# Mixture stage: LayerNorm application moved from the vector engine to the scalar engine, attention normalisation moved to GpSimd, and unit slots re-timed

A Trainium2 kernel in raw Bass, reviewed for correctness before it was run.

## The reference

~~~python
import numpy as np
import jax
import jax.numpy as jnp
def _softmax(x, axis=-1):
    return jax.nn.softmax(x, axis=axis)
def _gelu(x):
    return jax.nn.gelu(x, approximate=True)
def _silu(x):
    return jax.nn.silu(x)
def _sigmoid(x):
    return jax.nn.sigmoid(x)
def _layernorm(x, axis=-1, eps=1e-05):
    m = jnp.mean(x, axis=axis, keepdims=True)
    v = jnp.var(x, axis=axis, keepdims=True)
    return (x - m) / jnp.sqrt(v + eps)
def _scatter_add(tgt, idx, src, axis=0):
    return tgt.at[idx].add(src)
def _segment_sum(src, seg, n):
    return jax.ops.segment_sum(src, seg, n)
kernel_name = 'mk_seq_preln_d2_jaxref_r4_8c9ef9'
def setup_inputs(seed: int=0):
    np.random.seed(seed)
    _w = jnp.asarray
    def _L0_attn_setup():
        import jax, jax.numpy as jnp
        import numpy as np
        B, L, D, H = (2, 512, 256, 16)
        Dh = D // H
        key = jax.random.key(seed)
        kx, kq, kk, kv, ko = jax.random.split(key, 5)
        scale = 1.0 / np.sqrt(D)
        return {'x': jax.random.normal(kx, (B, L, D), dtype=jnp.float32), 'Wq': jax.random.normal(kq, (D, H, Dh), dtype=jnp.float32) * scale, 'Wk': jax.random.normal(kk, (D, H, Dh), dtype=jnp.float32) * scale, 'Wv': jax.random.normal(kv, (D, H, Dh), dtype=jnp.float32) * scale, 'Wout': jax.random.normal(ko, (H, Dh, D), dtype=jnp.float32) * (1.0 / np.sqrt(D))}
    _L0_attn_in = _L0_attn_setup()
    def _L0_ffn_setup():
        import jax, jax.numpy as jnp
        import numpy as np
        B, S, D, O, E, K = (4, 512, 256, 256, 8, 2)
        key = jax.random.key(seed)
        ks = jax.random.split(key, 5)
        scale_in = 1.0 / np.sqrt(D)
        x = jax.random.normal(ks[0], (B, S, D), dtype=jnp.float32)
        gate_w = jax.random.uniform(ks[1], (E, D), jnp.float32, -scale_in, scale_in)
        gate_b = jax.random.uniform(ks[2], (E,), jnp.float32, -scale_in, scale_in)
        expert_w = jax.random.uniform(ks[3], (E, D, O), jnp.float32, -scale_in, scale_in)
        expert_b = jax.random.uniform(ks[4], (E, O), jnp.float32, -scale_in, scale_in)
        return {'x': x, 'gate_w': gate_w, 'gate_b': gate_b, 'expert_w': expert_w, 'expert_b': expert_b}
    _L0_ffn_in = _L0_ffn_setup()
    def _L1_attn_setup():
        import jax, jax.numpy as jnp
        import numpy as np
        EMBED_DIM = 256
        NUM_HEADS = 16
        HEAD_DIM = EMBED_DIM // NUM_HEADS
        NUM_LANDMARKS = 64
        REG = 1e-06
        BATCH = 2
        SEQ = 2048
        def _sq_dists(X, L):
            Xn = jnp.sum(X * X, axis=-1, keepdims=True)
            Ln = jnp.sum(L * L, axis=-1, keepdims=True)
            XL = jnp.einsum('bhnd,bhkd->bhnk', X, L)
            return jnp.maximum(Xn + jnp.swapaxes(Ln, -2, -1) - 2.0 * XL, 0.0)
        key = jax.random.key(seed)
        ks = jax.random.split(key, 10)
        s = 0.02
        inp = {'query': jax.random.normal(ks[0], (BATCH, SEQ, EMBED_DIM), dtype=jnp.float32), 'Wq': jax.random.normal(ks[1], (EMBED_DIM, EMBED_DIM), dtype=jnp.float32) * s, 'bq': jnp.zeros((EMBED_DIM,), jnp.float32), 'Wk': jax.random.normal(ks[2], (EMBED_DIM, EMBED_DIM), dtype=jnp.float32) * s, 'bk': jnp.zeros((EMBED_DIM,), jnp.float32), 'Wv': jax.random.normal(ks[3], (EMBED_DIM, EMBED_DIM), dtype=jnp.float32) * s, 'bv': jnp.zeros((EMBED_DIM,), jnp.float32), 'Wo': jax.random.normal(ks[4], (EMBED_DIM, EMBED_DIM), dtype=jnp.float32) * s, 'bo': jnp.zeros((EMBED_DIM,), jnp.float32), 'temperature': jnp.asarray(float(HEAD_DIM), jnp.float32), 'landmark_idx': jnp.arange(NUM_LANDMARKS, dtype=jnp.int32) * (SEQ // NUM_LANDMARKS)}
        return inp
    _L1_attn_in = _L1_attn_setup()
    def _L1_ffn_setup():
        import jax, jax.numpy as jnp
        import numpy as np
        key = jax.random.key(seed)
        kx, kw = jax.random.split(key)
        x = jax.random.normal(kx, (32, 1024, 256), dtype=jnp.float32)
        weight = jax.random.normal(kw, (256, 256), dtype=jnp.float32) * 0.01
        return {'x': x, 'weight': weight}
    _L1_ffn_in = _L1_ffn_setup()
    _d = {'L0_attn_x': _L0_attn_in['x'], 'L0_attn_Wq': _L0_attn_in['Wq'], 'L0_attn_Wk': _L0_attn_in['Wk'], 'L0_attn_Wv': _L0_attn_in['Wv'], 'L0_attn_Wout': _L0_attn_in['Wout'], 'L0_ffn_gate_w': _L0_ffn_in['gate_w'], 'L0_ffn_gate_b': _L0_ffn_in['gate_b'], 'L0_ffn_expert_w': _L0_ffn_in['expert_w'], 'L0_ffn_expert_b': _L0_ffn_in['expert_b'], 'L1_attn_Wq': _L1_attn_in['Wq'], 'L1_attn_bq': _L1_attn_in['bq'], 'L1_attn_Wk': _L1_attn_in['Wk'], 'L1_attn_bk': _L1_attn_in['bk'], 'L1_attn_Wv': _L1_attn_in['Wv'], 'L1_attn_bv': _L1_attn_in['bv'], 'L1_attn_Wo': _L1_attn_in['Wo'], 'L1_attn_bo': _L1_attn_in['bo'], 'L1_attn_temperature': _L1_attn_in['temperature'], 'L1_attn_landmark_idx': _L1_attn_in['landmark_idx'], 'L1_ffn_weight': _L1_ffn_in['weight']}
    _x0 = _d['L0_attn_x']
    _d['L0_attn_x'] = jax.random.normal(jax.random.fold_in(jax.random.key(seed), 1), (1, 4096, 256), dtype=_x0.dtype)
    del _x0
    return _d
def reference(L0_attn_x, L0_attn_Wq, L0_attn_Wk, L0_attn_Wv, L0_attn_Wout, L0_ffn_gate_w, L0_ffn_gate_b, L0_ffn_expert_w, L0_ffn_expert_b, L1_attn_Wq, L1_attn_bq, L1_attn_Wk, L1_attn_bk, L1_attn_Wv, L1_attn_bv, L1_attn_Wo, L1_attn_bo, L1_attn_temperature, L1_attn_landmark_idx, L1_ffn_weight):
    def _L0_attn_ref(x, Wq, Wk, Wv, Wout):
        import jax, jax.numpy as jnp
        import numpy as np
        B, L, D, H = (2, 512, 256, 16)
        Dh = D // H
        q = jnp.einsum('bld,dhe->blhe', x, Wq)
        k = jnp.einsum('bld,dhe->blhe', x, Wk)
        v = jnp.einsum('bld,dhe->blhe', x, Wv)
        a = jnp.einsum('bqhd,bkhd->bhqk', q, k) / Dh ** 0.5
        Lq = x.shape[1]
        mask = jnp.tril(jnp.ones((1, 1, Lq, Lq), dtype=jnp.bool_))
        NEG_INF = jnp.finfo(jnp.float32).min
        a = jnp.where(mask, a, NEG_INF)
        a = jax.nn.softmax(a, axis=-1)
        o = jnp.einsum('bhqk,bkhd->bqhd', a, v)
        return jnp.einsum('blhe,hed->bld', o, Wout)
    def _L0_ffn_ref(x, gate_w, gate_b, expert_w, expert_b):
        import jax, jax.numpy as jnp
        import numpy as np
        B, S, D, O, E, K = (4, 512, 256, 256, 8, 2)
        logits = jnp.einsum('bsd,ed->bse', x, gate_w) + gate_b
        if K < E:
            topv, topi = jax.lax.top_k(logits, K)
            keep = jax.nn.one_hot(topi, E, dtype=jnp.float32).sum(axis=-2)
            logits = jnp.where(keep > 0, logits, -jnp.inf)
        gate_score = jax.nn.softmax(logits, axis=-1)
        expert_out = jnp.einsum('bsd,edo->bseo', x, expert_w) + expert_b
        out = jnp.einsum('bseo,bse->bso', expert_out, gate_score)
        return out
    def _L1_attn_ref(query, Wq, bq, Wk, bk, Wv, bv, Wo, bo, temperature, landmark_idx):
        import jax, jax.numpy as jnp
        import numpy as np
        EMBED_DIM = 256
        NUM_HEADS = 16
        HEAD_DIM = EMBED_DIM // NUM_HEADS
        NUM_LANDMARKS = 64
        REG = 1e-06
        BATCH = 2
        SEQ = 2048
        def _sq_dists(X, L):
            Xn = jnp.sum(X * X, axis=-1, keepdims=True)
            Ln = jnp.sum(L * L, axis=-1, keepdims=True)
            XL = jnp.einsum('bhnd,bhkd->bhnk', X, L)
            return jnp.maximum(Xn + jnp.swapaxes(Ln, -2, -1) - 2.0 * XL, 0.0)
        b, n, _ = query.shape
        Q = (query @ Wq.T + bq).reshape(b, n, NUM_HEADS, HEAD_DIM).transpose(0, 2, 1, 3)
        K = (query @ Wk.T + bk).reshape(b, n, NUM_HEADS, HEAD_DIM).transpose(0, 2, 1, 3)
        V = (query @ Wv.T + bv).reshape(b, n, NUM_HEADS, HEAD_DIM).transpose(0, 2, 1, 3)
        landmarks = K[:, :, landmark_idx, :]
        C_Q = _sq_dists(Q, landmarks)
        C_K = _sq_dists(K, landmarks)
        W_sq = C_K[:, :, landmark_idx, :]
        Phi_Q = jnp.exp(-C_Q / temperature)
        Phi_K = jnp.exp(-C_K / temperature)
        W_kernel = jnp.exp(-W_sq / temperature) + REG * jnp.eye(NUM_LANDMARKS, dtype=query.dtype)
        Z = jnp.einsum('bhnk,bhnd->bhkd', Phi_K, V)
        Y = jnp.linalg.solve(W_kernel, Z)
        out_unnorm = jnp.einsum('bhnk,bhkd->bhnd', Phi_Q, Y)
        Phi_K_sum = jnp.sum(Phi_K, axis=-2)[..., None]
        norm = jnp.einsum('bhnk,bhko->bhno', Phi_Q, jnp.linalg.solve(W_kernel, Phi_K_sum))
        norm = jnp.maximum(norm, 1e-10)
        out = out_unnorm / norm
        out = out.transpose(0, 2, 1, 3).reshape(b, n, EMBED_DIM)
        return out @ Wo.T + bo
    def _L1_ffn_ref(x, weight):
        import jax, jax.numpy as jnp
        import numpy as np
        b_weight = jnp.sign(weight)
        return jnp.einsum('bsi,oi->bso', x, b_weight)
    x = L0_attn_x
    x = x + _L0_attn_ref(_layernorm(x, axis=-1), L0_attn_Wq, L0_attn_Wk, L0_attn_Wv, L0_attn_Wout)
    x = x + _L0_ffn_ref(_layernorm(x, axis=-1), L0_ffn_gate_w, L0_ffn_gate_b, L0_ffn_expert_w, L0_ffn_expert_b)
    x = x + _L1_attn_ref(_layernorm(x, axis=-1), L1_attn_Wq, L1_attn_bq, L1_attn_Wk, L1_attn_bk, L1_attn_Wv, L1_attn_bv, L1_attn_Wo, L1_attn_bo, L1_attn_temperature, L1_attn_landmark_idx)
    x = x + _L1_ffn_ref(_layernorm(x, axis=-1), L1_ffn_weight)
    return x
_drawn_inputs = setup_inputs
def setup_inputs(seed=0):
    import zlib
    import numpy as np
    out = dict(_drawn_inputs(seed))
    spreads = {'L1_attn_bq': (0.0, 0.8),
     'L1_attn_bk': (0.0, 0.8),
     'L1_attn_bv': (0.0, 0.285),
     'L1_attn_bo': (0.0, 0.1)}
    factors = {'L1_attn_Wq': 8.0, 'L1_attn_Wk': 8.0, 'L1_attn_Wv': 8.0}
    for name, (base, spread) in spreads.items():
        noise = np.random.default_rng([zlib.crc32(name.encode()), seed]).standard_normal(out[name].shape)
        drawn = base * np.exp(spread * noise) if base else spread * noise
        out[name] = jnp.asarray(drawn.astype(out[name].dtype))
    for name, factor in factors.items():
        out[name] = (out[name] * factor).astype(out[name].dtype)
    return out
~~~

## The kernel before

This version passed the check below.

Parts that the change does not touch are left out, as marked.

~~~python
from contextlib import ExitStack
import concourse.bass as bass
from concourse import mybir
F32 = mybir.dt.float32
BF16 = mybir.dt.bfloat16
I32 = mybir.dt.int32
ALU = mybir.AluOpType
ACT = mybir.ActivationFunctionType
AX = mybir.AxisListType.X
P = 128
N = 4096
D = 256
DC = D // P
H = 16
DH = D // H
T = 512
NT = N // T
SUB = T // P
G = 4
NG = H // G
E = 8
TOP = 2
M = 64
PAIRS = H // 2
LN_EPS = 1e-5
REG = 1e-6
NORM_MIN = 1e-10
MASKED = -3.0e38
def stage_sems(ctx, nc, stage, names):
    return {n: ctx.enter_context(nc.semaphore(f"{stage}_{n}")) for n in names}
# ... lines 31 to 36 left out
LOOP_SEMS = 54
# ... lines 38 to 48 left out
def bc(ap, axis, shape):
    return ap.unsqueeze(axis).broadcast_to(shape)
def ln_stats(dve, ch, x, st, mv, s_var):
    for s in range(SUB):
        ch.step(dve.bn_stats(st[:, s, :], x[:, s, :]))
    ch.wait()
    for s in range(SUB):
        dve.bn_aggr(mv[:, s, :], st[:, s, :]).then_inc(s_var, 1)
def ln_rstd(pool, ch, mv, rstd, neghalf, s_var, n_var, s_rstd):
    pool.wait_ge(s_var, n_var)
    ch.link(pool.tensor_scalar(rstd[:, :], mv[:, :, 1], LN_EPS, None, ALU.add))
    pool.tensor_tensor(rstd[:, :], rstd[:, :], neghalf[:, 0:SUB], ALU.pow).then_inc(s_rstd, 1)
def ln_apply(dve, x, xn, mv, rstd, s_rstd, n_rstd, s_xn):
    dve.wait_ge(s_rstd, n_rstd)
    for s in range(SUB):
        dve.tensor_scalar(xn[:, s, :], x[:, s, :], mv[:, s, 0:1], rstd[:, s:s + 1],
                          ALU.subtract, ALU.mult).then_inc(s_xn, 1)
def transpose_tile(pe, ps, bank, xn, ident, s_xn, n_xn, s_ps):
    for s in range(SUB):
        pe.wait_ge(s_xn, n_xn + s + 1)
        for c in range(DC):
            last = pe.transpose(ps[:, bank + c, s * P:(s + 1) * P], xn[:, s, c * P:(c + 1) * P], ident[:, :])
    last.then_inc(s_ps, 1)
def setup(nc, io, k, ps):
    names = ["w_in", "sgn_in", "gate_in", "small_in", "pool", "dve", "id_ok", "tr_ps", "tr_sb", "sgn"]
    with ExitStack() as ctx:
        sem = stage_sems(ctx, nc, "setup", names)
        raw = ctx.enter_context(nc.sbuf_tensor("raw", [P, 5, DC, D], F32))
        sgn = ctx.enter_context(nc.sbuf_tensor("sgn", [P, DC, D], F32))
        neg = ctx.enter_context(nc.sbuf_tensor("neg", [P, DC, D], F32))
        graw = ctx.enter_context(nc.sbuf_tensor("graw", [E, D], F32))
        zeros = ctx.enter_context(nc.sbuf_tensor("zeros", [P, 8, P], F32))
        idx = ctx.enter_context(nc.sbuf_tensor("idx", [P, M], I32))
        under = ctx.enter_context(nc.sbuf_tensor("under", [P, M], F32))
        m8 = ctx.enter_context(nc.sbuf_tensor("m8", [P, 8], F32))
        i8 = ctx.enter_context(nc.sbuf_tensor("i8", [P, 8, 8], F32))
        weights = [("L1_attn_Wq", k.wq1), ("L1_attn_Wk", k.wk1), ("L1_attn_Wv", k.wv1), ("L1_attn_Wo", k.wo1),
                   ("L1_ffn_weight", k.wf)]
        with nc.Block() as block:
# ... lines 88 to 164 left out
            def _(dve):
# ... lines 166 to 169 left out
                ch.wait()
                dve.tensor_tensor(sgn[:], sgn[:], neg[:], ALU.subtract).then_inc(sem["sgn"], 1)
                for i, (_, dst) in enumerate(weights):
                    dve.wait_ge(sem["tr_ps"], i + 1)
# ... lines 174 to 189 left out
def project(nc, io, k, ps, scr):
    XP, QP, VP = 0, 2, 6
    names = ["x_in", "dve", "pool", "var", "rstd", "xn", "xt_ps", "xt", "qk_ps", "v_ps", "p1", "rest", "p2", "p3", "v", "out"]
    with ExitStack() as ctx:
        sb = lambda n, shape, dt=F32: ctx.enter_context(nc.sbuf_tensor(n, shape, dt))
# ... lines 195 to 217 left out
        def step(i, start, products):
            with nc.Block() as block:
                @block.sync
                def _(sp):
                    if start:
                        sp.dma_start(x[:], io["L0_attn_x"].rearrange("o (i s p) d -> (o i) p s d", s=SUB, p=P)[i + 1]).then_inc(sem["x_in"], 16)
                    if products:
                        for a, dst in ((0, scr.q), (1, scr.k)):
                            for n, made in enumerate(("p1", "p2", "p3")):
                                sp.wait_ge(sem[made], 2 * (a + 1))
                                sp.dma_start(dst.rearrange("a (c p) (i n) -> i a p c n", c=DC, n=T)[i, n],
                                             part[:, a, n]).then_inc(sem["out"], 16)
                        sp.wait_ge(sem["v"], 1)
                        sp.dma_start(scr.v.rearrange("(i s p) n -> i p s n", s=SUB, p=P)[i],
# ... lines 232 to 234 left out
                def _(dve):
                    ch = Chain(dve, sem["dve"])
                    def remainder(o):
                        a, c = o // DC, o % DC
                        dve.wait_ge(sem["p1"], o + 1)
                        dve.scalar_tensor_tensor(out=rest[:, o, :], in0=ps[:, QP + o, :], scalar=scale[a], in1=part[:, a, 0, c, :],
                                                 op0=ALU.mult, op1=ALU.subtract).then_inc(sem["rest"], 1)
                    if products:
                        remainder(0)
# ... lines 244 to 254 left out
                def _(pool):
                    ch = Chain(pool, sem["pool"])
                    for o in range(4):
                        if products:
                            a, c = o // DC, o % DC
                            pool.wait_ge(sem["p2"], o + 1)
                            pool.tensor_tensor(part[:, a, 2, c, :], rest[:, o, :], part[:, a, 1, c, :], ALU.subtract).then_inc(sem["p3"], 1)
                        if start and o == 1:
                            ln_rstd(pool, ch, mv, rstd, k.neghalf, sem["var"], SUB, sem["rstd"])
# ... lines 264 to 280 left out
                def _(act):
                    def second(o):
                        a, c = o // DC, o % DC
                        act.wait_ge(sem["rest"], o + 1)
                        act.activation(part[:, a, 1, c, :], rest[:, o, :], ACT.Copy).then_inc(sem["p2"], 1)
                    if products:
                        for o in range(4):
                            a, c = o // DC, o % DC
                            act.wait_ge(sem["qk_ps"], o + 1)
                            act.activation(part[:, a, 0, c, :], ps[:, QP + o, :], ACT.Copy, scale=scale[a]).then_inc(sem["p1"], 1)
                            if o:
                                second(o - 1)
# ... lines 293 to 304 left out
TILES = [7, 0, 2, 6, 3, 1, 5, 4]
QSLOTS = 8
KROWS = 6 * DH
SROWS = KROWS + 2
QPARTS = (0, 0, 1, 1, 0, 2)
KPARTS = (0, 1, 0, 1, 2, 0)
MAXSLOTS = 3
OSLOTS = 4
AHEAD = 4
LEAD = 1
def tile(n):
    return TILES[n % len(TILES)]
def attend_schedule(first, end):
    HOP, ROWS_IN, LOAD, COPY = 0.15, 2.5, 2.5, 0.6
# ... lines 319 to 387 left out
def attend(nc, io, k, ps, scr):
    NTL = len(TILES)
# ... lines 390 to 392 left out
    LT = max(TILES[:LEAD]) + 1
    def off(n, c):
        return max(0, c - SUB * TILES[n]) * P
    names = [f"k_in{i}" for i in range(NT)] + [f"v_in{i}" for i in range(NT)] + [f"q_in{n}" for n in range(NTL)] + \
            [f"rows_in{n}" for n in range(NTL)] + [f"stored{n}" for n in range(NTL)] + \
            ["lead_in", "scores", "probs", "summed", "max_ps", "max_used", "neg_max", "turned", "out_sb", "dve", "ones"]
    with ExitStack() as ctx:
        sb = lambda n, shape, dt=F32: ctx.enter_context(nc.sbuf_tensor(n, shape, dt))
# ... lines 401 to 413 left out
        AV, RING = 4, 5
        def group(g, steps, first, end):
# ... lines 416 to 418 left out
            with nc.Block() as block:
# ... lines 420 to 566 left out
                def _(dve):
                    ch = Chain(dve, sem["dve"])
                    for i, u in enumerate(ring):
# ... lines 570 to 573 left out
                        if u[0] == "m":
# ... lines 575 to 578 left out
                            if (s, b, j) == (SUB - 1, t, G - 1):
# ... lines 580 to 585 left out
                                dve.scalar_tensor_tensor(out=cb[:, n % 2, :, :, 1], in0=nms, scalar=-1.0, in1=cb[:, n % 2, :, :, 0],
                                                         op0=ALU.mult, op1=ALU.subtract).then_inc(sem["neg_max"], 1)
                                dve.wait_ge(sem["neg_max"], n - first + 1)
                        else:
# ... lines 590 to 593 left out
                            dve.engine_nop().then_inc(sem["max_used"], 1)
                @block.gpsimd
                def _(pool):
                    if not whole:
                        pool.memset(kb[KROWS:SROWS, :, :], 1.0).then_inc(sem["ones"], 1)
                        pool.wait_ge(sem["ones"], 1)
            nc.all_engine_barrier(sems_to_clear=cleared(sem))
        lead_only = [st for st in attend_schedule(LEAD, NTL + LEAD) if st[0] in "mt" and st[1] >= NTL]
        group(-1, lead_only, NTL, NTL + LEAD)
        with nc.Fori(0, NG - 1) as g:
            group(g, attend_schedule(LEAD, NTL + LEAD), LEAD, NTL + LEAD)
        group(NG - 1, attend_schedule(LEAD, NTL), LEAD, NTL)
FINISH_NORM, FINISH_APPLY, START_SCALE, START_ADD, START_APPLY, START_GATE, START_PICK, START_BIAS = 0, 1, 2, 4, 6, 9, 11, 13
def mix(nc, io, k, ps, scr):
    XP, TP, EP, LP = 0, 2, 4, 7
    EBANKS = 3
    UNITS = SUB * E // 2
    names = ["x_in", "o_in", "den_in", "dve", "pool", "on", "o_ps", "var", "rstd", "xn", "tn_ps", "tn", "gl_ps", "expo",
             "expd", "gate", "gt_ps", "gt", "bias_ps", "e_ps", "e_used", "now", "x1_now", "gate_now", "f_var", "f_rstd", "f_xn",
             "f_ps", "f_out", "hot", "l_ps"]
    with ExitStack() as ctx:
        sb = lambda n, shape, dt=F32: ctx.enter_context(nc.sbuf_tensor(n, shape, dt))
        wsem = stage_sems(ctx, nc, "mixw", ["in_", "zero", "lrow", "lt_ps", "lt", "den", "inv", "stored"])
        sem = loop_sems(k.loop_sems, names)
        wout, we, eb = sb("w_out", [P, DC, D]), sb("w_e", [P, DC, E, D]), sb("e_bias", [E, D])
        o, den = sb("o_c", [P, DC, T]), sb("den_c", [P, DC, T])
        x = sb("x_c", [P, SUB, D])
        x1, xt, gate = sb("x1_c", [P, SUB, D]), sb("xt_c", [P, DC, T]), sb("gate", [P, SUB, E])
        x1n, xtn, gaten = sb("x1_next", [P, SUB, D]), sb("xt_next", [P, DC, T]), sb("gate_next", [P, SUB, E])
        xn, fn = sb("xn_c", [P, SUB, D]), sb("fn_c", [P, SUB, D])
        st, mv, rstd = sb("st_c", [P, SUB, 6]), sb("mv_c", [P, SUB, 2]), sb("rstd_c", [P, SUB])
        fst, fmv, frstd = sb("fst_c", [P, SUB, 6]), sb("fmv_c", [P, SUB, 2]), sb("frstd_c", [P, SUB])
        lg, gm, gs = sb("lg", [P, SUB, E]), sb("gm", [P, SUB]), sb("gs", [P, SUB])
        more, ties = sb("more", [P, SUB, E, E]), sb("ties", [P, SUB, E, E])
        rank, ex = sb("rank", [P, SUB, E]), sb("ex", [P, SUB, E])
        gt = sb("gt", [E, T])
        hot, tok = sb("hot", [P, SUB, M]), k.tok
        lx = sb("lx", [M, D])
        inv = sb("inv_den", [P, T])
        with nc.Block() as block:
            @block.sync
            def _(sp):
                for i in range(NT):
                    sp.dma_start(inv[i * H:(i + 1) * H, :], scr.o.rearrange("(h r) n -> r h n", h=H)[DH][:, i * T:(i + 1) * T])\
                      .then_inc(wsem["den"], 16)
                sp.dma_start(wout[:], io["L0_attn_Wout"].rearrange("(c h) e n -> (h e) c n", c=DC)).then_inc(wsem["in_"], 16)
                for e in range(E):
# ... lines 641 to 647 left out
            def _(dve):
                dve.wait_ge(wsem["den"], 16 * NT)
                dve.reciprocal(inv[:], inv[:]).then_inc(wsem["inv"], 1)
                dve.memset(hot[:], 0.0).then_inc(wsem["zero"], 1)
            @block.tensor
            def _(pe):
                pe.wait_ge(wsem["zero"], 1)
                pe.matmul(ps[0:M, LP, 0:D], hot[:, 0, :], hot[:].rearrange("p s m -> p (s m)"), start=True, stop=True).then_inc(wsem["lrow"], 1)
                pe.wait_ge(wsem["lrow"], 1)
        def half(ap, bank, s):
            return ap[:, bank + s // 2, (s % 2) * D:(s % 2 + 1) * D]
        def step(i, start, experts, finish):
            with nc.Block() as block:
                @block.sync
                def _(sp):
                    if start:
                        ov = scr.o.rearrange("(c h two e) (i n) -> i two c h e n", c=DC, two=2, e=DH, n=T)
                        rv = scr.r.rearrange("i (c h) n -> i c h n", c=DC)
                        for c in range(DC):
                            sp.dma_start(den[:, c], bc(rv[i + 1, c], 1, [H // DC, DH, T])).then_inc(sem["den_in"], 16)
                            sp.dma_start(o[:, c], ov[i + 1, 0, c]).then_inc(sem["o_in"], 16)
                        sp.dma_start(x[:], io["L0_attn_x"].rearrange("o (i s p) d -> (o i) p s d", s=SUB, p=P)[i + 1]).then_inc(sem["x_in"], 16)
                @block.tensor
                def _(pe):
                    def project_out():
                        pe.wait_ge(sem["on"], 1)
                        for s in range(SUB):
                            for c in range(DC):
                                mm = pe.matmul(half(ps, XP, s), o[:, c, s * P:(s + 1) * P], wout[:, c, :], start=(c == 0), stop=(c == DC - 1))
                            mm.then_inc(sem["o_ps"], 1)
                    def gate_logits():
                        pe.wait_ge(sem["tn"], 1)
                        for s in range(SUB):
                            for c in range(DC):
                                mm = pe.matmul(ps[:, XP, s * E:(s + 1) * E], xtn[:, c, s * P:(s + 1) * P], k.gate_w[:, c, :],
                                               start=(c == 0), stop=(c == DC - 1))
                        mm.then_inc(sem["gl_ps"], 1)
                    def gate_rows():
                        pe.wait_ge(sem["gate"], 1)
                        for s in range(SUB):
# ... lines 688 to 694 left out
                    def landmark_rows():
                        pe.wait_ge(sem["hot"], 1)
                        for s in range(SUB):
                            mm = pe.matmul(ps[0:M, LP, 0:D], hot[:, s, :], fn[:, s, :], start=False, stop=True, skip_group_check=True)
                        mm.then_inc(sem["l_ps"], 1)
                    for n in range(UNITS):
                        if experts:
                            s, e = n // (E // 2), 2 * (n % (E // 2))
                            if n % (E // 2) == 0:
                                pe.wait_ge(sem["now"], s + 1)
                            if n >= EBANKS:
                                pe.wait_ge(sem["e_used"], n - EBANKS + 1)
                            for c in range(DC):
                                mm = pe.matmul(ps[:, EP + n % EBANKS, :], xt[:, c, s * P:(s + 1) * P],
                                               we[:, c, e:e + 2, :].rearrange("p e n -> p (e n)"), start=(c == 0), stop=(c == DC - 1))
                            mm.then_inc(sem["e_ps"], 1)
                        if finish and n == FINISH_APPLY + 2:
                            transpose_tile(pe, ps, TP, fn, k.ident, sem["f_xn"], 0, sem["f_ps"])
                            landmark_rows()
                        if start and n == START_SCALE + 1:
                            project_out()
                        if start and n == START_APPLY + 1:
                            if finish:
                                pe.wait_ge(sem["f_out"], 1)
                            transpose_tile(pe, ps, TP, xn, k.ident, sem["xn"], 0, sem["tn_ps"])
                        if start and n == START_APPLY + 2:
                            gate_logits()
                        if start and n == START_PICK + 1:
                            gate_rows()
                        if start and n == START_PICK + 2:
                            gated_biases()
                @block.vector
                def _(dve):
                    ch = Chain(dve, sem["dve"])
                    def gate_ranks():
                        full = [P, SUB, E, E]
                        dve.wait_ge(sem["gl_ps"], 1)
                        ch.link(dve.tensor_tensor(lg[:], ps[:, XP, 0:SUB * E].rearrange("p (s e) -> p s e", s=SUB),
                                                  bc(k.gate_b[:, :], 1, [P, SUB, E]), ALU.add))
                        ch.step(dve.tensor_reduce(gm[:], lg[:], AX, ALU.max))
                        ch.step(dve.tensor_tensor(more[:], bc(lg[:], 2, full), bc(lg[:], 3, full), ALU.is_gt))
                        ch.step(dve.tensor_tensor(ties[:], bc(lg[:], 2, full), bc(lg[:], 3, full), ALU.is_equal))
                        ch.wait()
                        dve.tensor_tensor(lg[:], lg[:], bc(gm[:], 2, [P, SUB, E]), ALU.subtract).then_inc(sem["expd"], 1)
                        ch.link(dve.tensor_tensor(ties[:], ties[:], bc(k.before[:], 1, full), ALU.mult))
                        ch.step(dve.tensor_tensor(more[:], more[:], ties[:], ALU.add))
                    def gate_weights():
# ... lines 742 to 746 left out
                        ch.link(dve.reciprocal(gs[:], gs[:]))
                        dve.tensor_tensor(gaten[:], gaten[:], bc(gs[:], 2, [P, SUB, E]), ALU.mult).then_inc(sem["gate"], 1)
                    if experts:
                        dve.tensor_copy(gate[:], gaten[:]).then_inc(sem["gate_now"], 1)
                    for n in range(UNITS):
                        if experts:
# ... lines 753 to 760 left out
                                                             in1=(x1n if n == 0 else x1)[:, s, :], op0=ALU.mult, op1=ALU.add))
                            to = k.x2[:, bass.ds(i * SUB + s, 1), :].rearrange("p o d -> p (o d)") if e == E - 2 else x1[:, s, :]
                            dve.scalar_tensor_tensor(out=to, in0=bank[:, D:2 * D], scalar=gate[:, s, e + 1:e + 2],
                                                     in1=x1[:, s, :], op0=ALU.mult, op1=ALU.add).then_inc(sem["e_used"], 1)
                            if not e == E - 2:
                                dve.wait_ge(sem["e_used"], n + 1)
                        if finish and n == FINISH_NORM:
                            for s in range(SUB):
                                ch.step(dve.bn_stats(fst[:, s, :], k.x2[:, bass.ds((i - 1) * SUB + s, 1), :].rearrange("p o d -> p (o d)")))
                            ch.wait()
                            for s in range(SUB):
                                dve.bn_aggr(fmv[:, s, :], fst[:, s, :]).then_inc(sem["f_var"], 1)
                            ch.link(dve.tensor_tensor(hot[:], bc(k.idx[:, :], 1, [P, SUB, M]), bc(tok[:], 2, [P, SUB, M]), ALU.is_equal))
                            dve.tensor_scalar(tok[:], tok[:], float(T), None, ALU.add).then_inc(sem["hot"], 1)
                        if finish and n == FINISH_APPLY:
                            dve.wait_ge(sem["f_rstd"], 1)
                            for s in range(SUB):
                                dve.tensor_scalar(fn[:, s, :], k.x2[:, bass.ds((i - 1) * SUB + s, 1), :].rearrange("p o d -> p (o d)"),
                                                  fmv[:, s, 0:1], frstd[:, s:s + 1], ALU.subtract, ALU.mult).then_inc(sem["f_xn"], 1)
                        if start and n == START_SCALE:
                            dve.wait_ge(sem["den_in"], 32)
                            dve.wait_ge(sem["o_in"], 32)
                            dve.tensor_tensor(o[:], o[:], den[:], ALU.mult).then_inc(sem["on"], 1)
                        if start and n == START_ADD:
                            dve.wait_ge(sem["x_in"], 16)
                            if experts:
                                dve.wait_ge(sem["x1_now"], 1)
                            for s in range(SUB):
                                dve.wait_ge(sem["o_ps"], 2 * (s // 2) + 2)
                                ch.step(dve.tensor_tensor(x1n[:, s, :], x[:, s, :], half(ps, XP, s), ALU.add))
                            ch.wait()
                            ln_stats(dve, ch, x1n, st, mv, sem["var"])
                        if start and n == START_APPLY:
                            ln_apply(dve, x1n, xn, mv, rstd, sem["rstd"], 1, sem["xn"])
                        if start and n == START_GATE:
                            gate_ranks()
                        if start and n == START_PICK:
                            gate_weights()
                        if start and n == START_BIAS:
                            dve.wait_ge(sem["bias_ps"], 1)
                            for s in range(SUB):
                                ch.step(dve.tensor_tensor(x1n[:, s, :], x1n[:, s, :], half(ps, XP, s), ALU.add))
                @block.gpsimd
                def _(pool):
                    ch = Chain(pool, sem["pool"])
                    if experts:
                        pool.tensor_copy(x1[:, 1:], x1n[:, 1:]).then_inc(sem["x1_now"], 1)
                    if finish:
                        ln_rstd(pool, ch, fmv, frstd, k.neghalf, sem["f_var"], SUB, sem["f_rstd"])
                    if start:
                        ln_rstd(pool, ch, mv, rstd, k.neghalf, sem["var"], SUB, sem["rstd"])
                @block.scalar
                def _(act):
                    if experts:
                        for s in range(SUB):
                            act.activation(xt[:, :, s * P:(s + 1) * P], xtn[:, :, s * P:(s + 1) * P], ACT.Copy).then_inc(sem["now"], 1)
                    if finish:
                        act.wait_ge(sem["f_ps"], 1)
                        act.activation(k.xn3t[:, :, bass.ds((i - 1) * T, T)], ps[:, TP:TP + DC, :], ACT.Copy).then_inc(sem["f_out"], 1)
                    if start:
                        act.wait_ge(sem["tn_ps"], 1)
                        if experts:
                            act.wait_ge(sem["now"], SUB)
                        act.activation(xtn[:], ps[:, TP:TP + DC, :], ACT.Copy).then_inc(sem["tn"], 1)
                        act.wait_ge(sem["expd"], 1)
                        act.activation(ex[:], lg[:], ACT.Exp).then_inc(sem["expo"], 1)
                        act.wait_ge(sem["gt_ps"], 1)
                        act.activation(gt[:], ps[0:E, XP + 1, :], ACT.Copy).then_inc(sem["gt"], 1)
            nc.all_engine_barrier(sems_to_clear=cleared(sem))
        step(-1, start=True, experts=False, finish=False)
        step(0, start=True, experts=True, finish=False)
        with nc.Fori(1, NT - 1) as i:
            step(i, start=True, experts=True, finish=True)
# ... lines 834 to 847 left out
NROW, OROW = 64, 96
LROWS = OROW + 1
def landmark_operands(nc, io, k, ps, la, lk, scr):
    with ExitStack() as ctx:
        sb = lambda n, shape, dt=F32: ctx.enter_context(nc.sbuf_tensor(n, shape, dt))
# ... lines 853 to 856 left out
        with nc.Block() as block:
            @block.tensor
            def _(pe):
                for c in range(DC):
                    for ic in range(DC):
                        mm = pe.matmul(ps[:, 0, c * M:(c + 1) * M], k.wk1[:, ic, c * P:(c + 1) * P], k.lxt[:, ic, :],
                                       start=(ic == 0), stop=(ic == DC - 1))
                mm.then_inc(sem["l_ps"], 1)
                pe.wait_ge(sem["sq"], 2)
                pe.matmul(ps[NROW:NROW + 32, 1, 0:G * M], k.sel[:, :], sql[:].rearrange("p g m -> p (g m)"), start=True, stop=True,
# ... lines 867 to 877 left out
            def _(dve):
                ch = Chain(dve, sem["dve"])
                ch.step(dve.memset(lk[OROW:LROWS], 1.0))
                for g in range(G):
                    ch.step(dve.tensor_copy(la[NROW:NROW + 32, g], k.blk1[NROW:NROW + 32]))
                dve.wait_ge(sem["l_ps"], 1)
                for g in range(G):
                    r, c = 64 * (g % 2), g // 2
                    ch.step(dve.tensor_scalar(lk[0:64, g, :], ps[r:r + 64, 0, c * M:(c + 1) * M], k.bk1[r:r + 64, c:c + 1], None, ALU.add))
                ch.wait()
                for g in range(G):
                    ch.step(dve.tensor_tensor(la[0:64, g], bc(lk[0:64, g, :], 1, [64, G, M]), k.blk2[:], ALU.mult))
                dve.tensor_tensor(sql[:], lk[0:64], lk[0:64], ALU.mult).then_inc(sem["sq"], 1)
                ch.wait()
                dve.tensor_tensor(sq[:], laf[0:64], laf[0:64], ALU.mult).then_inc(sem["sq"], 1)
                dve.wait_ge(sem["n_ps"], 2)
                ch.step(dve.tensor_copy(lk[NROW:NROW + 32], ps[NROW:NROW + 32, 1, 0:G * M].rearrange("p (g m) -> p g m", g=G)))
                ch.link(dve.tensor_copy(laf[OROW:LROWS].rearrange("p (b g) m -> p b (g m)", b=2), ps[OROW:LROWS, 2:4, :]))
                dve.engine_nop().then_inc(sem["ready"], 1)
                dve.wait_ge(sem["w_ps"], 1)
                dve.tensor_scalar(wm[:].rearrange("p (b h) m -> p b (h m)", b=2), ps[0:M, 4:6, :], 0.0, None, ALU.max).then_inc(sem["w"], 1)
                dve.wait_ge(sem["w"], 2)
                dve.tensor_tensor(wm[:], wm[:], bc(k.regi[:], 1, [M, H, M]), ALU.add).then_inc(sem["w"], 1)
            @block.scalar
            def _(act):
                act.wait_ge(sem["w"], 1)
                act.activation(wm[:], wm[:], ACT.Exp, scale=k.negt[0:M, 0:1]).then_inc(sem["w"], 1)
            @block.sync
            def _(sp):
# ... lines 907 to 922 left out
def operand_act(act, ps, a, b, sq, sem, PB, NB):
    for g in range(G):
        r, c = 64 * (g % 2), g // 2
        act.wait_ge(sem["a_ps"], c + 1)
        act.activation(a[0:64, g, :], ps[r:r + 64, PB + c, :], ACT.Identity, bias=b[r:r + 64, c:c + 1]).then_inc(sem["a_in"], 1)
    act.wait_ge(sem["a_in"], G)
    act.activation(sq[:], a[0:64], ACT.Square).then_inc(sem["sq"], 1)
# ... lines 930 to 932 left out
OPERAND = ["a_ps", "a_in", "sq", "an_ps", "an_in"]
KEY_STEPS = (("D0",), ("D1",), ("K0",), ("Z0", "D2"), ("D3",), ("Z1",), ("K1", "Z2"), ("V", "Z3", "N"))
def keys(nc, io, k, ps, scr, winv, zt, acc):
    KP, PV, CP, ZP = 0, 1, 2, 6
    SWEEPS = M // NT
    with ExitStack() as ctx:
        sb = lambda n, shape, dt=F32: ctx.enter_context(nc.sbuf_tensor(n, shape, dt))
# ... lines 940 to 969 left out
        def step(i, start, features):
            with nc.Block() as block:
# ... lines 972 to 1026 left out
                def _(dve):
                    ch = Chain(dve, sem["dve"])
                    def sweep(p):
# ... lines 1030 to 1038 left out
                        ch.link(dve.tensor_tensor(u[:], bc(sc[:], 2, [P, 8, M]), bc(col[:], 1, [P, 8, M]), ALU.mult))
                        dve.tensor_tensor(w[:], w[:], u[:], ALU.subtract).then_inc(sem["swept"], 1)
                        dve.wait_ge(sem["swept"], p + 1)
                    if features:
                        dve.tensor_copy(spread[:], k.spread[:, bass.ds(i, 1), :].rearrange("p o n -> p (o n)")).then_inc(sem["spread"], 1)
                    for p in range(SWEEPS):
                        if features:
# ... lines 1046 to 1053 left out
                def _(act):
                    def shift(c):
# ... lines 1056 to 1058 left out
                        for h in range(2):
                            act.activation(a[0:64, 2 * c + h, :], ps[64 * h:64 * h + 64, KP, :], ACT.Identity,
                                           bias=k.bk1[64 * h:64 * h + 64, c:c + 1]).then_inc(sem["a_in"], 1)
                    for s in range(SUB + 1):
                        if features:
# ... lines 1064 to 1071 left out
                            if s > 0:
                                act.wait_ge(sem["clamp"], s)
                                if s > 2:
                                    act.wait_ge(sem["z_ps"], s - 2)
                                    act.wait_ge(sem["acc"], s - 2)
                                act.activation(phi[:, (s - 1) % 2], cl[:, (s - 1) % 2], ACT.Exp, scale=k.negt[:, 0:1]).then_inc(sem["phi"], 1)
                    if start:
                        if not features:
# ... lines 1080 to 1098 left out
        with nc.Block() as block:
            @block.vector
            def _(dve):
                dve.scalar_tensor_tensor(out=w[:], in0=own.rearrange("p i j -> p j i"), scalar=2.0, in1=w[:],
                                         op0=ALU.mult, op1=ALU.subtract).then_inc(wsem["done"], 1)
            @block.sync
            def _(sp):
# ... lines 1106 to 1112 left out
def solve(nc, io, k, ps, winv, zt, acc):
    with ExitStack() as ctx:
        sb = lambda n, shape, dt=F32: ctx.enter_context(nc.sbuf_tensor(n, shape, dt))
        sem = stage_sems(ctx, nc, "solve", ["zt", "s_ps", "z_ps", "z", "y_ps", "y"])
        z = sb("z_s", [P, PAIRS, 2 * DH + 2])
        with nc.Block() as block:
            @block.vector
            def _(dve):
                dve.tensor_tensor(zt[:].rearrange("p c (h m) -> p c h m", m=M), ps[:, 6:8, :].rearrange("p c (h m) -> p c h m", m=M),
                                  bc(k.headmask[:], 1, [P, DC, 8, M]), ALU.mult).then_inc(sem["zt"], 1)
                dve.wait_ge(sem["z_ps"], 1)
                for r in range(PAIRS):
# ... lines 1125 to 1127 left out
                dve.tensor_tensor(z[:, :, 2 * DH:], bc(ps[:, 2, 0:PAIRS], 2, [P, PAIRS, 2]), bc(k.half[:, :], 1, [P, PAIRS, 2]),
                                  ALU.mult).then_inc(sem["z"], 1)
                dve.wait_ge(sem["y_ps"], 1)
                yv = ps[:, 3, 0:PAIRS * 64].rearrange("p (r n) -> p r n", n=64)
# ... lines 1132 to 1148 left out
def landmarks(nc, io, k, ps, scr):
    with ExitStack() as ctx:
        sb = lambda n, shape, dt=F32: ctx.enter_context(nc.sbuf_tensor(n, shape, dt))
        winv = sb("winv", [P, PAIRS, P])
        zt, acc = sb("zt", [P, DC, T]), sb("acc", [P, H * M])
        with ExitStack() as inner:
            lk = inner.enter_context(nc.sbuf_tensor("lk", [P, G, M], F32))
# ... lines 1156 to 1158 left out
OUT_PROJECT, WEIGH, START_QUERIES, OUT_NORM = 3, 3, 5, 5
def queries(nc, io, k, ps, out):
    BP, QP, CP, YP = 0, 2, 4, 6
    with ExitStack() as ctx:
        sb = lambda n, shape, dt=F32: ctx.enter_context(nc.sbuf_tensor(n, shape, dt))
# ... lines 1164 to 1179 left out
        def step(i, start, features, output):
            with nc.Block() as block:
# ... lines 1182 to 1188 left out
                def _(pe):
# ... lines 1190 to 1194 left out
                    def linear():
                        pe.wait_ge(sem["xt"], 1)
                        for s in range(SUB):
                            for c in range(DC):
                                mm = pe.matmul(half(BP, s), xt4[:, c, s * P:(s + 1) * P], k.wf[:, c, :], start=(c == 0), stop=(c == DC - 1))
                            mm.then_inc(sem["f_ps"], 1)
                    def weigh(c):
                        pe.wait_ge(sem["phi"], 4 * c + 4)
# ... lines 1203 to 1230 left out
                def _(dve):
                    ch = Chain(dve, sem["dve"])
                    def normalise(c):
# ... lines 1234 to 1236 left out
                        if output and c == 0:
                            dve.wait_ge(sem["o_ps"], SUB)
                        dve.tensor_tensor(ot[:, c], ps[:, (YP, CP)[c], :], nr[:, c], ALU.mult).then_inc(sem["on"], 1)
                    for r in range(PAIRS):
                        if features:
                            dve.wait_ge(sem["c_ps"], r + 1)
                            if r >= 2:
                                dve.wait_ge(sem["phi"], r - 1)
                            dve.tensor_scalar(cl[:, r % 2], ps[:, CP + r % 2, :], 0.0, None, ALU.max).then_inc(sem["clamp"], 1)
                        if output and r == OUT_PROJECT:
                            dve.wait_ge(sem["xb"], 1)
# ... lines 1248 to 1258 left out
                    if output:
                        for s in range(SUB):
                            dve.wait_ge(sem["f_ps"], 2 * (s // 2) + 2)
                            dve.tensor_tensor(x4[:, s, :], x3[:, s, :], half(BP, s), ALU.add).then_inc(sem["res"], 1)
                @block.gpsimd
# ... lines 1264 to 1270 left out
                def _(act):
                    for r in range(PAIRS):
                        if features:
                            act.wait_ge(sem["clamp"], r + 1)
                            act.activation(phi[:, r], cl[:, r % 2], ACT.Exp, scale=k.negt[:, 0:1]).then_inc(sem["phi"], 1)
                    if output:
                        act.wait_ge(sem["xt_ps"], 1)
# ... lines 1278 to 1291 left out
def build(nc, io, out, stages=("project", "attend", "mix", "landmarks", "queries")):
    scr = Names()
    scr.q = nc.dram_tensor("q_parts", (3, D, N), BF16, kind="Internal").ap()
    scr.k = nc.dram_tensor("k_parts", (3, D, N), BF16, kind="Internal").ap()
    scr.v = nc.dram_tensor("v_ones", (N, H * 2 * DH), F32, kind="Internal").ap()
    scr.o = nc.dram_tensor("attn_sums", (H * 2 * DH, N), F32, kind="Internal").ap()
    scr.r = nc.dram_tensor("weight_sums_inverse", (NT, H, T), F32, kind="Internal").ap()
    scr.w = nc.dram_tensor("kernel_matrix", (H, M, M), F32, kind="Internal").ap()
    scr.wi = nc.dram_tensor("kernel_inverse", (H, M, M), F32, kind="Internal").ap()
    with ExitStack() as ctx:
        sb = lambda n, shape, dt=F32: ctx.enter_context(nc.sbuf_tensor(n, shape, dt))
        ps = ctx.enter_context(nc.psum_tensor("ps", [P, 8, T], F32))
        k = Names()
        k.loop_sems = [ctx.enter_context(nc.semaphore(f"loop_{i}")) for i in range(LOOP_SEMS)]
# ... lines 1306 to 1342 left out
_INS = ["L0_attn_x", "L0_attn_Wq", "L0_attn_Wk", "L0_attn_Wv", "L0_attn_Wout", "L0_ffn_gate_w", "L0_ffn_gate_b",
        "L0_ffn_expert_w", "L0_ffn_expert_b", "L1_attn_Wq", "L1_attn_bq", "L1_attn_Wk", "L1_attn_bk", "L1_attn_Wv",
        "L1_attn_bv", "L1_attn_Wo", "L1_attn_bo", "L1_attn_temperature", "L1_attn_landmark_idx", "L1_ffn_weight"]
def kernel(**inputs):
# ... lines 1347 to 1352 left out
    for name in _INS:
# ... lines 1354 to 1357 left out
        io[name] = nc.dram_tensor(f"in_{name}", a.shape, _mybir.dt.from_np(a.dtype), kind="ExternalInput").ap()
    out = nc.dram_tensor("out_x", (1, N, D), F32, kind="ExternalOutput").ap()
# ... lines 1360 to 1363 left out
~~~

## The change

The vector engine is the busiest engine in `mix`, so work is taken off it. Both LayerNorm applications become ScalarE `Identity` activations computing `x * rstd + off`, with `off = -mean * rstd` prepared on GpSimd by `ln_offset`. The multiply of the attention sums by the inverse denominators also goes to GpSimd, one channel half at a time. The constants that place start and finish work among the sixteen expert units are re-spaced to suit the new producers.

~~~diff
--- before.py
+++ after.py
@@ -62,8 +62,16 @@
     dve.wait_ge(s_rstd, n_rstd)
     for s in range(SUB):
         dve.tensor_scalar(xn[:, s, :], x[:, s, :], mv[:, s, 0:1], rstd[:, s:s + 1],
                           ALU.subtract, ALU.mult).then_inc(s_xn, 1)
+def ln_offset(pool, ch, mv, rstd, off, s_rstd, n_rstd, s_off):
+    pool.wait_ge(s_rstd, n_rstd)
+    ch.link(pool.tensor_tensor(off[:, :], mv[:, :, 0], rstd[:, :], ALU.mult))
+    pool.tensor_scalar(off[:, :], off[:, :], -1.0, None, ALU.mult).then_inc(s_off, 1)
+def ln_affine(act, part, xn, rstd, off, s_off, n_off, s_xn):
+    act.wait_ge(s_off, n_off)
+    for s in range(SUB):
+        act.activation(xn[:, s, :], part(s), ACT.Identity, bias=off[:, s:s + 1], scale=rstd[:, s:s + 1]).then_inc(s_xn, 1)
 def transpose_tile(pe, ps, bank, xn, ident, s_xn, n_xn, s_ps):
     for s in range(SUB):
         pe.wait_ge(s_xn, n_xn + s + 1)
         for c in range(DC):
@@ -602,16 +610,16 @@
         group(-1, lead_only, NTL, NTL + LEAD)
         with nc.Fori(0, NG - 1) as g:
             group(g, attend_schedule(LEAD, NTL + LEAD), LEAD, NTL + LEAD)
         group(NG - 1, attend_schedule(LEAD, NTL), LEAD, NTL)
-FINISH_NORM, FINISH_APPLY, START_SCALE, START_ADD, START_APPLY, START_GATE, START_PICK, START_BIAS = 0, 1, 2, 4, 6, 9, 11, 13
+FINISH_NORM, FINISH_HOT, FINISH_TURN, START_OUT, START_ADD, START_TURN, START_GATE, START_PICK, START_BIAS = 0, 1, 3, 4, 5, 9, 11, 13, 14
 def mix(nc, io, k, ps, scr):
     XP, TP, EP, LP = 0, 2, 4, 7
     EBANKS = 3
     UNITS = SUB * E // 2
     names = ["x_in", "o_in", "den_in", "dve", "pool", "on", "o_ps", "var", "rstd", "xn", "tn_ps", "tn", "gl_ps", "expo",
              "expd", "gate", "gt_ps", "gt", "bias_ps", "e_ps", "e_used", "now", "x1_now", "gate_now", "f_var", "f_rstd", "f_xn",
-             "f_ps", "f_out", "hot", "l_ps"]
+             "f_ps", "f_out", "hot", "l_ps", "off", "f_off"]
     with ExitStack() as ctx:
         sb = lambda n, shape, dt=F32: ctx.enter_context(nc.sbuf_tensor(n, shape, dt))
         wsem = stage_sems(ctx, nc, "mixw", ["in_", "zero", "lrow", "lt_ps", "lt", "den", "inv", "stored"])
         sem = loop_sems(k.loop_sems, names)
@@ -622,8 +630,9 @@
         x1n, xtn, gaten = sb("x1_next", [P, SUB, D]), sb("xt_next", [P, DC, T]), sb("gate_next", [P, SUB, E])
         xn, fn = sb("xn_c", [P, SUB, D]), sb("fn_c", [P, SUB, D])
         st, mv, rstd = sb("st_c", [P, SUB, 6]), sb("mv_c", [P, SUB, 2]), sb("rstd_c", [P, SUB])
         fst, fmv, frstd = sb("fst_c", [P, SUB, 6]), sb("fmv_c", [P, SUB, 2]), sb("frstd_c", [P, SUB])
+        off, foff = sb("off_c", [P, SUB]), sb("foff_c", [P, SUB])
         lg, gm, gs = sb("lg", [P, SUB, E]), sb("gm", [P, SUB]), sb("gs", [P, SUB])
         more, ties = sb("more", [P, SUB, E, E]), sb("ties", [P, SUB, E, E])
         rank, ex = sb("rank", [P, SUB, E]), sb("ex", [P, SUB, E])
         gt = sb("gt", [E, T])
@@ -669,9 +678,9 @@
                         sp.dma_start(x[:], io["L0_attn_x"].rearrange("o (i s p) d -> (o i) p s d", s=SUB, p=P)[i + 1]).then_inc(sem["x_in"], 16)
                 @block.tensor
                 def _(pe):
                     def project_out():
-                        pe.wait_ge(sem["on"], 1)
+                        pe.wait_ge(sem["on"], DC)
                         for s in range(SUB):
                             for c in range(DC):
                                 mm = pe.matmul(half(ps, XP, s), o[:, c, s * P:(s + 1) * P], wout[:, c, :], start=(c == 0), stop=(c == DC - 1))
                             mm.then_inc(sem["o_ps"], 1)
@@ -707,22 +716,22 @@
                             for c in range(DC):
                                 mm = pe.matmul(ps[:, EP + n % EBANKS, :], xt[:, c, s * P:(s + 1) * P],
                                                we[:, c, e:e + 2, :].rearrange("p e n -> p (e n)"), start=(c == 0), stop=(c == DC - 1))
                             mm.then_inc(sem["e_ps"], 1)
-                        if finish and n == FINISH_APPLY + 2:
+                        if finish and n == FINISH_TURN:
                             transpose_tile(pe, ps, TP, fn, k.ident, sem["f_xn"], 0, sem["f_ps"])
                             landmark_rows()
-                        if start and n == START_SCALE + 1:
+                        if start and n == START_OUT:
                             project_out()
-                        if start and n == START_APPLY + 1:
+                        if start and n == START_TURN:
                             if finish:
                                 pe.wait_ge(sem["f_out"], 1)
                             transpose_tile(pe, ps, TP, xn, k.ident, sem["xn"], 0, sem["tn_ps"])
-                        if start and n == START_APPLY + 2:
+                        if start and n == START_TURN + 1:
                             gate_logits()
+                        if start and n == START_PICK:
+                            gate_rows()
                         if start and n == START_PICK + 1:
-                            gate_rows()
-                        if start and n == START_PICK + 2:
                             gated_biases()
                 @block.vector
                 def _(dve):
                     ch = Chain(dve, sem["dve"])
@@ -769,19 +778,11 @@
                                 ch.step(dve.bn_stats(fst[:, s, :], k.x2[:, bass.ds((i - 1) * SUB + s, 1), :].rearrange("p o d -> p (o d)")))
                             ch.wait()
                             for s in range(SUB):
                                 dve.bn_aggr(fmv[:, s, :], fst[:, s, :]).then_inc(sem["f_var"], 1)
+                        if finish and n == FINISH_HOT:
                             ch.link(dve.tensor_tensor(hot[:], bc(k.idx[:, :], 1, [P, SUB, M]), bc(tok[:], 2, [P, SUB, M]), ALU.is_equal))
                             dve.tensor_scalar(tok[:], tok[:], float(T), None, ALU.add).then_inc(sem["hot"], 1)
-                        if finish and n == FINISH_APPLY:
-                            dve.wait_ge(sem["f_rstd"], 1)
-                            for s in range(SUB):
-                                dve.tensor_scalar(fn[:, s, :], k.x2[:, bass.ds((i - 1) * SUB + s, 1), :].rearrange("p o d -> p (o d)"),
-                                                  fmv[:, s, 0:1], frstd[:, s:s + 1], ALU.subtract, ALU.mult).then_inc(sem["f_xn"], 1)
-                        if start and n == START_SCALE:
-                            dve.wait_ge(sem["den_in"], 32)
-                            dve.wait_ge(sem["o_in"], 32)
-                            dve.tensor_tensor(o[:], o[:], den[:], ALU.mult).then_inc(sem["on"], 1)
                         if start and n == START_ADD:
                             dve.wait_ge(sem["x_in"], 16)
                             if experts:
                                 dve.wait_ge(sem["x1_now"], 1)
@@ -789,10 +790,8 @@
                                 dve.wait_ge(sem["o_ps"], 2 * (s // 2) + 2)
                                 ch.step(dve.tensor_tensor(x1n[:, s, :], x[:, s, :], half(ps, XP, s), ALU.add))
                             ch.wait()
                             ln_stats(dve, ch, x1n, st, mv, sem["var"])
-                        if start and n == START_APPLY:
-                            ln_apply(dve, x1n, xn, mv, rstd, sem["rstd"], 1, sem["xn"])
                         if start and n == START_GATE:
                             gate_ranks()
                         if start and n == START_PICK:
                             gate_weights()
@@ -806,19 +805,29 @@
                     if experts:
                         pool.tensor_copy(x1[:, 1:], x1n[:, 1:]).then_inc(sem["x1_now"], 1)
                     if finish:
                         ln_rstd(pool, ch, fmv, frstd, k.neghalf, sem["f_var"], SUB, sem["f_rstd"])
+                        ln_offset(pool, ch, fmv, frstd, foff, sem["f_rstd"], 1, sem["f_off"])
                     if start:
+                        for c in range(DC):
+                            if c == 0:
+                                pool.wait_ge(sem["den_in"], 16 * DC)
+                                pool.wait_ge(sem["o_in"], 16 * DC)
+                            pool.tensor_tensor(o[:, c], o[:, c], den[:, c], ALU.mult).then_inc(sem["on"], 1)
                         ln_rstd(pool, ch, mv, rstd, k.neghalf, sem["var"], SUB, sem["rstd"])
+                        ln_offset(pool, ch, mv, rstd, off, sem["rstd"], 1, sem["off"])
                 @block.scalar
                 def _(act):
                     if experts:
                         for s in range(SUB):
                             act.activation(xt[:, :, s * P:(s + 1) * P], xtn[:, :, s * P:(s + 1) * P], ACT.Copy).then_inc(sem["now"], 1)
                     if finish:
+                        ln_affine(act, lambda s: k.x2[:, bass.ds((i - 1) * SUB + s, 1), :].rearrange("p o d -> p (o d)"),
+                                  fn, frstd, foff, sem["f_off"], 1, sem["f_xn"])
                         act.wait_ge(sem["f_ps"], 1)
                         act.activation(k.xn3t[:, :, bass.ds((i - 1) * T, T)], ps[:, TP:TP + DC, :], ACT.Copy).then_inc(sem["f_out"], 1)
                     if start:
+                        ln_affine(act, lambda s: x1n[:, s, :], xn, rstd, off, sem["off"], 1, sem["xn"])
                         act.wait_ge(sem["tn_ps"], 1)
                         if experts:
                             act.wait_ge(sem["now"], SUB)
                         act.activation(xtn[:], ps[:, TP:TP + DC, :], ACT.Copy).then_inc(sem["tn"], 1)
~~~

## The check

The check is the build for the chip, then a run in the instruction-level simulator with its race detector on. The run must end, and the outputs must be finite and agree with the reference within bounds. The ways it can end:

A. it passes
B. a data race: two accesses to the same memory (SBUF, PSUM or DRAM) that nothing orders, a PSUM bank conflict among them
C. a semaphore race: a wait that different increments can meet, or an increment or clear that is not ordered with a wait and can change what the wait sees
D. deadlock or hang: instructions wait on each other for ever, whether the build finds the cycle, the simulator stops, or the run times out
E. NaN or inf turns up in an output or on the way
F. wrong values: finite, but they differ from the reference by more than the check allows
G. a read of memory that was never written or still holds another tile's data, or an access out of bounds
H. the build refuses the kernel: no space, an operand or instruction that the hardware rules do not allow, or a check of the builder such as low-precision accumulation
I. the chip stops the program with an error

## The review, before the run

**Cycles between engines, highest risk.** In each trip PE and DVE do the expert unit first and the extra work after it. A full step (`start`, `experts`, `finish`) traces as follows.
- n=0: DVE makes `f_var`. Pool then makes `f_rstd` and `f_off`, and ACT makes `f_xn`. None of these needs a later PE unit.
- n=1: DVE makes `hot`, needing only `e_ps` 2.
- n=3: PE issues unit 3 (`e_used` 1), then waits on `f_xn` and `hot`. Both come from DVE trips 0 and 1.
- n=4: PE waits on `on` >= 2. Pool reaches those multiplies after `f_off` and the DMA waits.
- n=5: DVE needs `e_ps` 6 and `o_ps` 4. PE has left trip 4 by then.
- n=9: PE waits on `f_out` and `xn`. `xn` follows from `var` (DVE n=5), then Pool `off`, then ACT, which has already passed `f_ps`.
- n=10 and 11: `gate_logits` waits on `tn`, and `gate_ranks` waits on `gl_ps`.
- n=13: `gate_rows` and `gate_weights` now share a trip. PE issues unit 13 (needs `e_used` 11), giving `e_ps` 14, before it waits on `gate`. DVE therefore passes unit 13 and produces `gate`.
- n=14: `gated_biases` and the bias add share a trip in the same way. PE unit 15 then needs `e_used` 13, which is done.

Without `experts` or `finish` there are fewer waits, and `if finish:` guards `f_out`. No cycle found.

**Semaphore counts.** `names` grows from 31 to 33, against `LOOP_SEMS = 54`. `on` gets `DC` = 2 increments from Pool, and PE waits on `DC`. `den_in` and `o_in` each get two DMAs of 16, waited at `16 * DC` = 32. `f_off` and `off` get one increment each. `xn` and `f_xn` still get `SUB`, now all from ACT in order. All are cleared at the barrier.

**`off`, `rstd`, `mv`.** Pool waits on its own `rstd` increment before reading it, links the product, then negates in place and increments. ACT waits on `off`, which covers `rstd` as well. `mv` is complete because `ln_rstd` waited for `SUB` increments.

**`x1n`.** DVE's adds are followed by `ch.wait()`, then the stats, `var`, Pool, `off` and ACT's read. DVE overwrites `x1n` at n=14. That is ordered after ACT's read by `xn`, PE's transposes, `tn`, `gl_ps` and the later gate waits. Pool's early copy of `x1n` is still guarded by `x1_now`.

**`k.x2`, now read by ACT.** ACT reads blocks `(i-1)*SUB+s` while DVE writes `i*SUB+s`, so they are disjoint. Unit 15's write in the previous step is not waited on by DVE in that step; the barrier orders it. The passing version already leaned on this: after `step(-1)` the unwaited bias adds into `x1n` are read by Pool in the next step. The barrier must therefore drain.

**`o`, `fn`, `hot`, `tok`.** PE reads `o` only after both Pool halves. `landmark_rows` reads `fn` after `transpose_tile` has waited for all four `f_xn`. `ch.link` completes `hot` before the `tok` update increments `hot`.

**PSUM.** Banks 2 and 3 are reused at n=9 after `f_out`. Bank 0 is rewritten by `gate_logits` after DVE's reads, through `var` and `xn`. Bank 1 is rewritten by the biases after `gt`, assuming the omitted `gated_biases` waits on it. Expert banks 4 to 6 are unchanged.

**Legality.** GpSimd touches only SBUF. ACT takes `[P,1]` pointers for scale and bias, which the Trainium skill's "ScalarE: Activation LUTs" allows. `Identity` with a bias pointer is used elsewhere in the kernel, and ACT already uses a dynamic slice for `xn3t`. The two new tiles take 16 bytes per partition each. The removed constants have no visible remaining use.

**Numerics.** `x*rstd - mean*rstd` differs from the old form by a few 1e-7, since the mean is small against the spread. Only a top-2 near tie could magnify that, and it is improbable over 4096 tokens.

Least trusted: ACT's dynamic read of `k.x2` across the barrier, then the n=13 and n=14 trips that PE and DVE now share.

A 0.88, B 0.04, C 0.01, D 0.03, E 0.005, F 0.015, G 0.005, H 0.01, I 0.005

Forecast: A.

## The result

The version passed the check.

## An earlier try

An earlier version of this change failed with a semaphore race:

~~~text
SemaphoreRace: Pool (I-11570) waits for semaphore $102 loop_2 >= 16, which can be met by SP (I-11472) (incremented it to 16) and also by SP (I-11474) (incremented it to 32): on hardware the wait may pass after either.
~~~

From that version to this one:

~~~diff
--- before.py
+++ after.py
@@ -803,20 +803,21 @@
                 def _(pool):
                     ch = Chain(pool, sem["pool"])
                     if experts:
                         pool.tensor_copy(x1[:, 1:], x1n[:, 1:]).then_inc(sem["x1_now"], 1)
                     if finish:
                         ln_rstd(pool, ch, fmv, frstd, k.neghalf, sem["f_var"], SUB, sem["f_rstd"])
                         ln_offset(pool, ch, fmv, frstd, foff, sem["f_rstd"], 1, sem["f_off"])
                     if start:
                         for c in range(DC):
-                            pool.wait_ge(sem["den_in"], 16 * (c + 1))
-                            pool.wait_ge(sem["o_in"], 16 * (c + 1))
+                            if c == 0:
+                                pool.wait_ge(sem["den_in"], 16 * DC)
+                                pool.wait_ge(sem["o_in"], 16 * DC)
                             pool.tensor_tensor(o[:, c], o[:, c], den[:, c], ALU.mult).then_inc(sem["on"], 1)
                         ln_rstd(pool, ch, mv, rstd, k.neghalf, sem["var"], SUB, sem["rstd"])
                         ln_offset(pool, ch, mv, rstd, off, sem["rstd"], 1, sem["off"])
                 @block.scalar
                 def _(act):
                     if experts:
                         for s in range(SUB):
                             act.activation(xt[:, :, s * P:(s + 1) * P], xtn[:, :, s * P:(s + 1) * P], ACT.Copy).then_inc(sem["now"], 1)
                     if finish:
~~~

## Why

The earlier try decides which place was fragile. It made Pool wait for each half of the attention sums separately, with `pool.wait_ge(sem["den_in"], 16 * (c + 1))`. SP issues two DMAs on that semaphore, one per `c`, each adding 16, and nothing orders their completions. A count of 16 therefore does not show which half has landed, or that either has landed in full.

The tool said so: Pool's wait for `loop_2 >= 16` "can be met by SP (I-11472) (incremented it to 16) and also by SP (I-11474) (incremented it to 32)". `den_in` stands at position 2 of `names`, which fits `loop_2`, though the body of `loop_sems` is left out. The `o_in` wait had the same shape. The report names one race only, so whether `o_in` would have been flagged next is not run.

The passing version waits once, before the first multiply, for `16 * DC` = 32 on both semaphores. Only both DMAs together can bring a semaphore to 32. The old vector code waited for 32 as well. The two multiplies remain separate, and PE waits for both with `pe.wait_ge(sem["on"], DC)`.

Intermediate counts are not wrong in themselves. `transpose_tile` still waits at `n_xn + s + 1`, with 1 to 4 increments on `xn`. Those increments now all come from ACT, one engine issuing them in order. They passed in the same run.

**Order inside Pool's stream.** The multiplies stand before `ln_rstd(pool, ch, mv, ...)`. PE's `project_out` at n=4 needs `on`, DVE's add at n=5 needs `o_ps`, and `var` follows that add. Had the multiplies stood after that `ln_rstd`, Pool would wait for `var` while the chain to `var` waited for Pool's `on`. That slip is not run.

**Order inside ACT's stream.** The finish `ln_affine` stands before the start one. PE at n=3 waits for `f_xn`. The start `off` depends on DVE's n=5, which needs `o_ps` from PE's n=4. With the two swapped, ACT would wait for `off` while PE at n=3 waited for ACT. Not run either.

**Shared trips.** At n=13 and n=14 PE and DVE both carry gate work. PE issues its expert unit before `gate_rows`, so DVE gets `e_ps` 14 and can reach `gate_weights`, which raises `gate`. The run ended, so no cycle exists here.

**`rstd` and `off`.** `ln_offset` begins with `pool.wait_ge(s_rstd, n_rstd)`, so Pool reads its own finished `rstd`. `ln_affine` itself waits only for `off`, and that increment lies behind the `rstd` one. One wait therefore covers both operands.

**`k.x2` read by ACT.** ACT reads blocks `(i - 1) * SUB + s` while DVE writes `i * SUB + s` in the same step. ACT's read is also behind `f_off`, hence `f_var`, hence the DVE `bn_stats` that read the same blocks. For the earlier write of those blocks, the move to ACT thus needs no ordering beyond what `bn_stats` already needed.

**Numerics.** `x * rstd + off` is the same affine form regrouped, and the outputs stayed within bounds.

The evidence leaves some things open. What orders unit 15's write of `k.x2` against the next step's `bn_stats` rests on the barrier or on lines left out, and the version before already passed with it. The margin of the numerics and the gain in time are not shown.

## On a chip

The pass says nothing of speed: the GPSIMD engine reference in the Trainium skill puts a two-input elementwise operation on GpSimd at about half the vector engine's rate, and this change moves one there, where PE waits for it. That the wait for 32 is also the safe one on silicon rests on the skill's DMA page, which reports that an early count can be filled by a later DMA's completions when two in flight share a semaphore.

## The review in hindsight

The forecast was right. The trace trip by trip decided it: it followed `on` to `o_ps`, `var`, `off` and `xn`, and it saw that PE issues unit 13 before waiting on `gate`.

One check was right but brief at the place where the earlier try had failed. "`den_in` and `o_in` each get two DMAs of 16, waited at `16 * DC` = 32" counts correctly but does not say why 32 is needed. The multiply runs one half at a time, so a wait of 16 per half is the tempting form. The `dma_start` for `den`, which the loop over `c` issues twice on one semaphore, shows why it is unsafe. The review gave C 0.01, which the pass bears out, and named other places as least trusted.

The `k.x2` suspicion was closed by analogy: "The barrier must therefore drain". A tighter closure was in the code. ACT waits for `f_off`, which lies behind the `bn_stats` of the same blocks, so the new reader is ordered after the earlier write if `bn_stats` is. The premise of "unwaited bias adds" also leans on `Chain`, whose body is left out.

## What to carry to other kernels

When work on a DMA-loaded buffer is split into parts, check whether the parts' DMAs share one semaphore. If they do and nothing orders their completions, a wait for a partial count can be met by either DMA, or by increments of both, so check that the wait is for the full sum and that nothing else increments that semaphore, or that each part has its own semaphore. Partial counts passed here where all the increments came from one compute engine in order. When work moves to another engine, also recheck its place in that engine's stream, since each wait there holds back everything after it.
